# A change to a kernel

A Trainium2 kernel in raw Bass. Each change is traced through the code before it is run; then its result is given, and at the end why.

## The inputs

The reference program's inputs, by name, type and shape:

~~~text
x: float32 [64, 32, 512]
cond_128: float32 [64, 128]
fside_S_0: float32 [32]
L0_cond_W0: float32 [128, 128]
L0_cond_b0: float32 [128]
L0_cond_W1: float32 [128, 128]
L0_cond_b1: float32 [128]
L0_cond_W2: float32 [128, 8]
L0_cond_b2: float32 [8]
L0_cond_weight: float32 [8, 32, 32, 1]
L0_cond_bias_k: float32 [8, 32]
L0_ffn_W_gate: float16 [1792, 512]
L0_ffn_W_up: float16 [1792, 512]
L0_ffn_W_down: float16 [512, 1792]
L1_cond_weight: float32 [32, 8, 9]
L1_cond_c_weight: float32 [32, 128]
L1_ffn_W_base: float32 [512, 512]
L1_ffn_b_base: float32 [512]
L1_ffn_W_router: float32 [8, 512]
L1_ffn_A_stack: float32 [8, 16, 512]
L1_ffn_B_stack: float32 [8, 512, 16]
L2_cond_W0: float32 [128, 128]
L2_cond_b0: float32 [128]
L2_cond_W1: float32 [128, 128]
L2_cond_b1: float32 [128]
L2_cond_W2: float32 [128, 8]
L2_cond_b2: float32 [8]
L2_cond_weight: float32 [8, 32, 32, 1]
L2_cond_bias_k: float32 [8, 32]
L2_ffn_router_weight: float32 [64, 512]
L2_ffn_router_bias: float32 [64]
L2_ffn_expert_bias: float32 [64, 512]
L3_cond_W0: float32 [128, 128]
L3_cond_b0: float32 [128]
L3_cond_W1: float32 [128, 128]
L3_cond_b1: float32 [128]
L3_cond_W2: float32 [128, 8]
L3_cond_b2: float32 [8]
L3_cond_weight: float32 [8, 32, 32, 1]
L3_cond_bias_k: float32 [8, 32]
L3_ffn_weight: float32 [512, 512]
L3_ffn_bias: float32 [512]
L3_ffn_gate_w: float32 [8, 512]
L3_ffn_in_channel_scale: float32 [8, 512]
L3_ffn_out_channel_scale: float32 [8, 512]
~~~

## The kernel

This version passes the check below. Parts that the changes do not touch are left out, as marked.

~~~python
from contextlib import ExitStack
import concourse.bass as bass
from concourse import mybir
F32 = mybir.dt.float32
F32R = mybir.dt.float32r
ALU = mybir.AluOpType
ACT = mybir.ActivationFunctionType
AX = mybir.AxisListType.X
P = 128
D = 512
S = D // P
ROWS = 32
NB = 64
TB = P // ROWS
NT = NB // TB
GT = 4
G = NT // GT
GB = GT * TB
TOK = GT * P
K = 8
# ... lines 21 to 26 left out
E2 = 64
LOWEST = -3.0e38
E3 = 8
NPAD = 96
TAPS, PAD = 9, 4
CB = 3
ds = bass.ds
def build(nc, A, out):
    ctx = ExitStack()
    with ctx:
        def sb(name, shape, dt=F32):
            return ctx.enter_context(nc.sbuf_tensor(name, shape, dt))
        def sem(name):
            return ctx.enter_context(nc.semaphore(name))
# ... lines 41 to 46 left out
        x_all = sb("x_all", [P, NT, D])
        xs = sb("xs", [P, GT, D])
        cT = sb("cT", [P, S, TOK])
        c_hi = sb("c_hi", [P, S, TOK], F32R)
        c_lo = sb("c_lo", [P, S, TOK], F32R)
        with ExitStack() as first:
            def sb0(name, dt):
                return first.enter_context(nc.sbuf_tensor(name, [P, 2, TOK], dt))
            silu, hff, h_hi, h_lo = sb0("silu", F32), sb0("hff", F32), sb0("h_hi", F32R), sb0("h_lo", F32R)
        c_hi_odd = sb("c_hi_odd", [P, S, TOK], F32R)
        c_lo_odd = sb("c_lo_odd", [P, S, TOK], F32R)
        agg = sb("agg", [P, 3, NT, ROWS])
        prod = sb("prod", [P, GT, K, ROWS])
        blk = sb("blk", [P, GT, P])
        bias_bc = sb("bias_bc", [P, TOK])
        pack_a = sb("pack_a", [P, NB + 3 * HID + 6])
        condT, net_w0, net_b = views(pack_a, NB, 3 * HID, 6)
        pack_d = sb("pack_d", [P, 3 * HID + 3 * K])
        net_w1, net_w2 = views(pack_d, 3 * HID, 3 * K)
        pack_b = sb("pack_b", [NB, 3 * K + P + NT * K + ROWS])
        b2, selrep, jmask, fside = views(pack_b, 3 * K, P, NT * K, ROWS)
        pack_c = sb("pack_c", [P, 3 * K * ROWS + 3 * ROWS + TB + P + ROWS])
        wk, kbias, bmask, ident, cwT = views(pack_c, 3 * K * ROWS, 3 * ROWS, TB, P, ROWS)
        wk = wk.rearrange("p (i k o) -> p i k o", i=3, k=K)
        h1 = sb("h1", [P, 3, NB])
        h2 = sb("h2", [P, 3, NB])
        att = sb("att", [NB, 3, K])
        att_m = sb("att_m", [NB, 3, NT * K])
        att_bc = sb("att_bc", [P, 3, NT * K])
        attT = sb("attT", [P, 3, NB])
        btab = sb("btab", [NB, 4, ROWS])
# ... lines 78 to 82 left out
        stat = sb("stat", [P, 4, GT])
        m8 = sb("m8", [P, GT, 8])
        t8 = sb("t8", [P, GT, 8])
        with ExitStack() as first:
            wl0 = first.enter_context(nc.sbuf_tensor("wl0", [P, M, 2 * S * P + D], F32R))
# ... lines 88 to 94 stand in the diff
        bbase = sb("bbase", [P, D])
        hm = sb("hm", [P, GT, P])
# ... lines 97 to 103 stand in the diff
        inc3 = sb("inc3", [P, D])
        outc3 = sb("outc3", [P, D])
        t1 = sb("t1", [P, GT, D])
        osc = sb("osc", [P, GT, D])
        wcat = sb("wcat", [P, GT, P])
        rcat = sb("rcat", [P, GT, P])
        eb_hi = sb("eb_hi", [P, D], F32R)
        eb_lo = sb("eb_lo", [P, D], F32R)
        sgn = sb("sgn", [P, S, D], F32R)
# ... lines 113 to 124 stand in the diff
        s_pack_b = sem("s_pack_b")
        s_pack_c = sem("s_pack_c")
        s_pack_d = sem("s_pack_d")
        s_x = sem("s_x")
# ... lines 129 to 131 left out
        s_weights23 = sem("s_weights23")
# ... lines 133 to 144 left out
        s_mix0 = sem("s_mix0")
        s_blk_half = sem("s_blk_half")
        s_bias_mm = sem("s_bias_mm")
        s_btab = sem("s_btab")
# ... lines 149 to 155 stand in the diff
        s_cT = [sem(f"s_cT{i}") for i in range(4)]
        s_product = [sem(f"s_product{i}") for i in range(4)]
        s_x_new = [sem(f"s_x_new{i}") for i in range(4)]
        s_c_hi = sem("s_c_hi")
        s_c_lo_even = sem("s_c_lo_even")
# ... lines 161 to 170 left out
        s_hm = sem("s_hm")
        s_hm_turned = sem("s_hm_turned")
        s_hmT = sem("s_hmT")
        s_base_bias = sem("s_base_bias")
# ... lines 175 to 189 stand in the diff
        s_rcat = sem("s_rcat")
        s_rcat_turned = sem("s_rcat_turned")
        s_wT3 = sem("s_wT3")
        s_in_scale = sem("s_in_scale")
# ... lines 194 to 199 left out
        s_bias3 = sem("s_bias3")
        s_rescaled = sem("s_rescaled")
        s_tail = sem("s_tail")
# ... lines 203 to 209 stand in the diff
        def _(sp):
            xd = A["x"].rearrange("(j p) n -> p j n", p=P)
            od = out.rearrange("(j p) n -> p j n", p=P)
            sp.dma_start(pack_a[:], A["pack_a"]).then_inc(s_pack_a, 16)
            sp.dma_start(pack_d[:], A["pack_d"]).then_inc(s_pack_d, 16)
# ... lines 215 to 225 stand in the diff
                    sp.wait_ge(s_cond_mm[1], g * GT)
                for s in range(S):
                    for b in range(TB):
# ... lines 229 to 239 stand in the diff
            sp.wait_ge(s_slice[M - 1], 16)
            sp.dma_start(x_all[:], xd).then_inc(s_x, 16)
            sp.dma_start(wconv[:], A["wconv"]).then_inc(s_wconv, 16)
            for g in range(1, G):
                bias(0, g)
                sp.wait_ge(s_cond_mm[0], g * S)
                sp.dma_start(xs[:], xd[:, g * GT:(g + 1) * GT, :]).then_inc(s_staged[0], 16)
                if g == 1:
                    sp.wait_ge(s_pad, 1)
                    regroup(0)
            bias(1, 0)
            sp.wait_ge(s_up, G * M)
# ... lines 252 to 264 stand in the diff
            for g in range(G):
                for j in range(g * GT, (g + 1) * GT):
                    sp.wait_ge(s_x_new[3], j + 1)
                    if j == NT - 1:
                        sp.wait_ge(s_tail, 1)
                    sp.dma_start(od[:, j, :], x_all[:, j, :]).then_inc(s_out, 16)
            sp.wait_ge(s_out, 16 * NT)
        @block.gpsimd
        def _(pool):
            pool.memset(stg[:, :, 0:P + 2:P + 1], 0.0).then_inc(s_pad, 1)
            def weights(m0, m1):
                for m in range(m0, m1):
                    pool.dma_start(wl0[:, m, :], A["wl0"][m]).then_inc(s_slice[m], 16)
# ... lines 278 to 282 left out
            def mix(i, q):
                a = att_bc[:, i, q * GT * K:(q + 1) * GT * K].rearrange("p (j k) -> p j k", k=K)
                step(pool.tensor_tensor(prod[:], a.unsqueeze(3).broadcast_to([P, GT, K, ROWS]),
                                        wk[:, i].unsqueeze(1).broadcast_to([P, GT, K, ROWS]), ALU.mult))
                for n in (4, 2):
                    step(pool.tensor_tensor(prod[:, :, 0:n], prod[:, :, 0:n], prod[:, :, n:2 * n], ALU.add))
                step(pool.tensor_tensor(agg[:, i, q * GT:(q + 1) * GT], prod[:, :, 0], prod[:, :, 1], ALU.add))
            def split_c(g):
                for s in (0, 2):
                    pool.wait_ge(s_c_hi, S * g + s + 1)
                    pool.tensor_tensor(c_lo[:, s], cT[:, s], c_hi[:, s].bitcast(F32), ALU.subtract).then_inc(s_c_lo_even, 1)
            def block_diagonal(l, g):
                if not isinstance(g, int) or g > 0:
                    pool.wait_ge(s_cond_mm[l], g * S)
                elif l > 0:
                    pool.wait_ge(s_cond_mm[{2: 0, 3: 2}[l]], G * S)
                pool.tensor_tensor(blk[:].rearrange("p j (b o) -> p j b o", b=TB),
                                   agg[:, COND[l], ds(g * GT, GT)].unsqueeze(2).broadcast_to([P, GT, TB, ROWS]),
                                   bmask.unsqueeze(1).unsqueeze(3).broadcast_to([P, GT, TB, ROWS]),
                                   ALU.mult).then_inc(s_blk[l], 1)
# ... lines 303 to 306 left out
            pool.tensor_tensor(terms.rearrange("p (b o) -> p b o", o=ROWS),
                               attT[:, 0, 0:GB].unsqueeze(2).broadcast_to([P, GB, ROWS]),
                               kbias[:, 0:ROWS].unsqueeze(1).broadcast_to([P, GB, ROWS]), ALU.mult).then_inc(s_terms, 1)
# ... lines 310 to 317 left out
            with pool.Fori(1, G) as g:
                block_diagonal(0, g)
                split_c(g)
            block_diagonal(2, 0)
            def base_bias(g):
                pool.wait_ge(s_weights1, 64)
                pool.wait_ge(s_staged[1], STG * (g + 1))
                xg = x_all[:, ds(g * GT, GT), :]
# ... lines 326 to 332 stand in the diff
            pool.tensor_tensor(eb_lo[:], eb2[:], eb_hi[:].bitcast(F32), ALU.subtract).then_inc(s_w_lo, 1)
            pool.wait_ge(s_w_lo, 1)
            for n, (w, src) in enumerate(((in_w, inc3), (out_w, outc3))):
                pool.tensor_tensor(w[half:P], src[half:P], w[half:P].bitcast(F32), ALU.subtract).then_inc(s_w_lo, 1)
                pool.wait_ge(s_w_lo, n + 2)
# ... lines 338 to 353 stand in the diff
                    pool.wait_ge(s_scaled_hi, S * g + s + 1)
                    pool.tensor_tensor(lo[:, s], cT[:, s], hi[:, s].bitcast(F32), ALU.subtract).then_inc(s_scaled_lo_even, 1)
            def bias_3(g):
                pool.wait_ge(s_cond_mm[3], S * (g + 1))
                xg = x_all[:, g * GT:(g + 1) * GT, :]
                pool.tensor_tensor(xg, xg, bias3[:].unsqueeze(1).broadcast_to([P, GT, D]), ALU.add).then_inc(s_bias3, 1)
            def finish_3(g, js):
                pool.wait_ge(s_bias3, g + 1)
                for j in js:
                    pool.wait_ge(s_rescaled, g * GT + j + 1)
                    xg = x_all[:, g * GT + j, :]
                    pool.tensor_tensor(xg, xg, t1[:, j], ALU.add).then_inc(s_x_new[3], 1)
            block_diagonal(3, 1)
            split_x(0)
            bias_3(0)
            for g in range(G - 1):
                if g + 2 < G:
                    block_diagonal(3, g + 2)
# ... lines 372 to 377 left out
            pool.tensor_tensor(x_all[:, NT - 1, 0:D // 2], x_all[:, NT - 1, 0:D // 2], t1[:, GT - 1, 0:D // 2],
                               ALU.add).then_inc(s_x_new[3], 1)
        @block.tensor
        def _(pe):
            def mm(o, l, r, start=True, stop=True):
                return pe.matmul(o, l, r, start=start, stop=stop)
            def cols(j):
                return slice(j * P, (j + 1) * P)
            pe.wait_ge(s_pack_a, 16)
            for i in range(3):
                mm(bank(i)[:, 0:NB], net_w0[:, i * HID:(i + 1) * HID], condT).then_inc(s_mlp, 1)
            pe.wait_ge(s_pack_d, 16)
            for i in range(3):
                pe.wait_ge(s_gelu, i + 1)
                mm(bank(3 + i)[:, 0:NB], net_w1[:, i * HID:(i + 1) * HID], h1[:, i]).then_inc(s_mlp, 1)
            for i in range(3):
                pe.wait_ge(s_gelu, 3 + i + 1)
                mm(bank(6)[0:NB, i * K:(i + 1) * K], h2[:, i], net_w2[:, i * K:(i + 1) * K]).then_inc(s_mlp, 1)
            pe.wait_ge(s_set, 2)
            for n in range(5):
                mm(bank(7)[:, 0:P], ones[:], ones[:])
            pe.wait_ge(s_att, 7)
            mm(bank(3)[:, 0:NT * K], selrep, att_m[:, 0]).then_inc(s_att_spread, 1)
            pe.wait_ge(s_pack_c, 16)
            pe.transpose(bank(0)[:, 0:NB], att_m[:, 0], ident[0:NB, 0:NB]).then_inc(s_att_turned, 1)
            pe.wait_ge(s_att, 9)
            mm(bank(2)[:, 0:2 * NT * K], selrep, att_m[:, 1:3].rearrange("b i n -> b (i n)")).then_inc(s_att_spread, 1)
            for i in (1, 2):
                ins = pe.transpose(bank(1)[:, (i - 1) * NB:i * NB], att_m[:, i], ident[0:NB, 0:NB])
            ins.then_inc(s_att_turned, 1)
            pe.wait_ge(s_terms, 1)
            mm(bank(0), ones[:], terms).then_inc(s_bias0, 1)
            def nothing():
# ... lines 411 to 422 stand in the diff
                for s, b in enumerate(banks):
                    before[s]()
                    cond_chunk(l, g, s, b)
            def gate_up(g, m):
# ... lines 427 to 431 left out
                for u, done in ((0, s_gate), (1, s_up)):
# ... lines 433 to 436 left out
                    for c, s in passes:
# ... lines 438 to 441 left out
                        first, last = s == 0 and c is c_hi, s == S - 1 and c is c_lo
                        ins = mm(bank(b + u), wl0[:, m, cols(u * S + s)], c[:, s], first, last)
                    ins.then_inc(done, 1)
            def down(g, m):
                pe.wait_ge(s_h_lo, g * M + m + 1)
                w = wl0[:, m, 2 * S * P:2 * S * P + D]
                for j in range(GT):
                    mm(bank(j), h_hi[:, m % 2, cols(j)], w, start=m == 0, stop=False)
                    ins = mm(bank(j), h_lo[:, m % 2, cols(j)], w, start=False, stop=m == M - 1)
                    if m == M - 1:
                        ins.then_inc(s_product[0], 1)
            def conv(g, j):
                if j == 0:
                    pe.wait_ge(s_staged[1], STG * (g + 1))
                for b in range(TB):
                    for c in range(CB):
                        ins = mm(bank(4 + j)[:, cols(b)], stg[:, j * TB + b, c:c + P], wconv[:, c],
                                 start=c == 0, stop=c == CB - 1)
                ins.then_inc(s_cond_mm[1], 1)
            def layer0(g, more):
# ... lines 462 to 466 left out
                if more:
                    cond(0, g + 1, UPPER, [nothing, nothing, lambda: pe.wait_ge(s_h, g * M + M), nothing])
# ... lines 469 to 475 left out
            pe.wait_ge(s_staged[0], 16)
            for ready, js in ((s_blk_half, (0, 1)), (s_blk[0], (2, 3))):
                pe.wait_ge(ready, 1)
                for s in range(S):
                    for j in js:
                        ins = mm(bank(4 + s)[:, cols(j)], xs[:, j, cols(s)], blk[:, j])
                    if 3 in js:
                        ins.then_inc(s_cond_mm[0], 1)
            pe.wait_ge(s_attT, 2)
            for l, i in COND.items():
                mm(bank(1)[0:NB, l * ROWS:(l + 1) * ROWS], attT[:, i], kbias[:, i * ROWS:(i + 1) * ROWS])
            mm(bank(1)[0:NB, ROWS:2 * ROWS], condT, cwT).then_inc(s_bias_mm, 1)
            with pe.Fori(0, G - 1) as g:
                layer0(g, True)
            layer0(G - 1, False)
            def lora_a_router(g):
                pe.wait_ge(s_weights1, 64)
                pe.wait_ge(s_cT[1], GT * g + GT)
                for j in range(GT):
                    for s in range(S):
                        ins = mm(bank(4 + j)[:, 0:AR], cT[:, s, cols(j)], war[:, s], s == 0, s == S - 1)
                ins.then_inc(s_lora_a, 1)
            def base(g):
                for j in range(GT):
                    for s in range(S):
                        mm(bank(j), cT[:, s, cols(j)], wbase[:, s], s == 0, False)
            def turn_hm(g):
                for j in range(GT):
                    ins = pe.transpose(bank(4)[:, cols(j)], hm[:, j], ident)
                ins.then_inc(s_hm_turned, 1)
            def lora_b(g):
                pe.wait_ge(s_hmT, g + 1)
                for j in range(GT):
                    mm(bank(j), hmT[:, cols(j)], wlb[:], False, True).then_inc(s_product[1], 1)
            def layer1(g, more):
                base(g)
                pe.wait_ge(s_hm, g + 1)
                if more:
                    for j in range(GT - 1):
                        conv(g + 1, j)
                    pe.wait_ge(s_cT[1], GT * (g + 1) + 1)
                    turn_hm(g)
                    conv(g + 1, GT - 1)
                    lora_b(g)
                    lora_a_router(g + 1)
                else:
# ... lines 522 to 560 stand in the diff
                    for s in range(S):
                        ins = mm(bank(4)[:, j * P:j * P + NPAD], cT[:, s, cols(j)], wr3[:, s], s == 0, s == S - 1)
                ins.then_inc(s_router3, 1)
            def sign_product(g, j, chunks=range(S)):
                hi, lo = halves(g)
                if chunks[0] == 0:
                    pe.wait_ge(s_osc, GT * g + j + 1)
                passes = [(part, s) for s in chunks for part in (hi, lo)]
                if j == 0:
                    passes = [(part, s) for part in (hi, lo) for s in chunks]
                for part, s in passes:
# ... lines 572 to 575 left out
                    first, last = s == 0 and part is hi, s == S - 1 and part is lo
                    ins = mm(bank(j), part[:, s, cols(j)], sgn[:, s], first, last)
                if last:
                    ins.then_inc(s_product[3], 1)
            def turn_routing(g):
                pe.wait_ge(s_rcat, g + 1)
                for j in range(GT):
                    ins = pe.transpose(bank(5)[:, cols(j)], rcat[:, j], ident)
# ... lines 584 to 595 stand in the diff
            def cond3(g):
                cond(3, g, UPPER, [(lambda s=s: pe.wait_ge(s_scaled, S * (g - 1) + s + 1)) for s in range(S)])
            lora_a_router(0)
            pe.wait_ge(s_x_new[0], G * GT)
# ... lines 600 to 609 stand in the diff
            turn_routing(0)
            in_scales(0)
            out_scales(0, (0, 1))
# ... lines 613 to 631 left out
        def _(act):
            def copy(o, i):
                return act.activation(o, i, ACT.Copy)
            act.dma_start(pack_b[:], A["pack_b"]).then_inc(s_pack_b, 16)
# ... lines 636 to 638 left out
            for n, dst in enumerate((h1, h2)):
                for i in range(3):
                    at = 3 * n + i
                    act.wait_ge(s_mlp, at + 1)
                    act.activation(dst[:, i], bank(at)[:, 0:NB], ACT.Gelu, bias=net_b[:, at:at + 1]).then_inc(s_gelu, 1)
            act.wait_ge(s_att, 3)
            act.activation(att[:], att[:], ACT.Exp).then_inc(s_aexp, 1)
# ... lines 646 to 651 left out
            copy(bias_bc[:], bank(0)).then_inc(s_bias_bc[0], 16)
            copy(att_bc[:, 1:3].rearrange("p i n -> p (i n)"), bank(2)[:, 0:2 * NT * K]).then_inc(s_att_bc, 1)
            act.wait_ge(s_mix0, 3)
            copy(att_bc[:, 0], bank(3)[:, 0:NT * K]).then_inc(s_att_bc, 1)
            def split_c(g):
                for s in range(S):
                    act.wait_ge(s_cT[0], S * g + s + 1)
                    copy(c_hi[:, s], cT[:, s]).then_inc(s_c_hi, 1)
            def layer0(g, more):
# ... lines 661 to 666 left out
                if more:
                    split_c(g + 1)
            split_c(0)
            act.wait_ge(s_bias_mm, 1)
            copy(btab[:].rearrange("b l o -> b (l o)"), bank(1)[0:NB, 0:4 * ROWS]).then_inc(s_btab, 1)
# ... lines 672 to 678 stand in the diff
            act.activation(sgn[:], wsg[:], ACT.Sign).then_inc(s_w_hi, 1)
            def exp(s_ready, s_done, g, width):
                act.wait_ge(s_ready, g + 1)
                act.activation(ex[:, :, 0:width], lg[:, :, 0:width], ACT.Exp).then_inc(s_done, 1)
            with act.Fori(0, G) as g:
# ... lines 684 to 706 stand in the diff
                copy(wT[:], bank(5)).then_inc(s_wT3, 1)
                def high(n):
                    act.wait_ge(s_scaled, S * g + n + 1)
                    copy(halves(g)[0][:, n], cT[:, n]).then_inc(s_scaled_hi, 1)
# ... lines 711 to 721 left out
        def _(dve):
            def tt(o, a, b, op):
                return dve.tensor_tensor(o, a, b, op)
# ... lines 725 to 729 left out
            tt(flat, bank(6)[0:NB, 0:3 * K], b2, ALU.add).then_inc(s_att, 1)
            dve.wait_ge(s_att, 1)
            dve.tensor_reduce(st0[:, 0], att[:], AX, ALU.max).then_inc(s_att, 1)
            dve.wait_ge(s_att, 2)
            tt(att[:], att[:], st0[:, 0].unsqueeze(2).broadcast_to([NB, 3, K]), ALU.subtract).then_inc(s_att, 1)
            dve.wait_ge(s_aexp, 1)
            dve.tensor_reduce(st0[:, 0], att[:], AX, ALU.add).then_inc(s_att, 1)
            dve.wait_ge(s_att, 4)
            dve.reciprocal(st0[:, 1], st0[:, 0]).then_inc(s_att, 1)
            dve.wait_ge(s_att, 5)
            tt(att[:], att[:], st0[:, 1].unsqueeze(2).broadcast_to([NB, 3, K]), ALU.mult).then_inc(s_att, 1)
            dve.wait_ge(s_att, 6)
            for i in range(3):
                tt(att_m[:, i].rearrange("b (j k) -> b j k", k=K), jmask.rearrange("b (j k) -> b j k", k=K),
                   att[:, i].unsqueeze(1).broadcast_to([NB, NT, K]), ALU.mult).then_inc(s_att, 1)
            dve.wait_ge(s_pack_c, 16)
            dve.wait_ge(s_att_spread, 1)
            for n in range(2):
                js = slice(n * GT // 2, (n + 1) * GT // 2)
                a = bank(3)[:, 0:GT * K].rearrange("p (j k) -> p j k", k=K)[:, js]
                half = [P, GT // 2, K, ROWS]
                tt(prod0[:, js], a.unsqueeze(3).broadcast_to(half), wk[:, 0].unsqueeze(1).broadcast_to(half),
                   ALU.mult).then_inc(s_mix0, 1)
                dve.wait_ge(s_mix0, 2 * n + 1)
                dve.tensor_reduce(agg[:, 0, js], prod0[:, js].rearrange("p j k o -> p j o k"), AX, ALU.add).then_inc(s_mix0, 1)
                dve.wait_ge(s_mix0, 2 * n + 2)
# ... lines 756 to 766 stand in the diff
                for j in range(GT):
                    dve.wait_ge(s_cond_mm[1], GT * g + j + 1)
                    o = cT[:, :, j * P:(j + 1) * P].rearrange("p s (b o) -> p b s o", o=ROWS)
                    tt(o, bank(4 + j).rearrange("p (b s o) -> p b s o", b=TB, s=S),
                       v[:, j * TB:(j + 1) * TB].unsqueeze(2).broadcast_to([P, TB, S, ROWS]), ALU.add).then_inc(s_cT[1], 1)
            def residual(l, g):
                for j in range(GT):
                    dve.wait_ge(s_product[l], GT * g + j + 1)
                    xt = x_all[:, ds(g * GT + j, 1), :]
                    tt(xt, xt, bank(j).unsqueeze(1), ALU.add).then_inc(s_x_new[l], 1)
            def split_c(g):
                for s in (1, 3):
                    dve.wait_ge(s_c_hi, S * g + s + 1)
                    tt(c_lo[:, s], cT[:, s], c_hi[:, s].bitcast(F32), ALU.subtract).then_inc(s_c_lo_odd, 1)
            def layer0(g, more):
                for m in range(M):
# ... lines 783 to 785 left out
                    tt(hff[:, m % 2], silu[:, m % 2], bank(5 + 2 * (m % 2)), ALU.mult).then_inc(s_h, 1)
                    dve.wait_ge(s_h_hi, n + 1)
                    tt(h_lo[:, m % 2], hff[:, m % 2], h_hi[:, m % 2].bitcast(F32), ALU.subtract).then_inc(s_h_lo, 1)
                if more:
                    cond(0, g + 1, UPPER)
# ... lines 791 to 795 left out
            cond(0, 0, UPPER)
            split_c(0)
            dve.wait_ge(s_btab, 1)
            tt(btab[:, 1], btab[:, 1], fside, ALU.add).then_inc(s_btab, 1)
            with dve.Fori(0, G - 1) as g:
                layer0(g, True)
            layer0(G - 1, False)
            def bc(v, n):
                return v.unsqueeze(2).broadcast_to([P, GT, n])
            def alone():
                dve.memset(scrap[:], 0.0)
            def linker(base, per, g):
                n = [0]
                def link(ins, apart=False):
                    n[0] += 1
                    ins.then_inc(s_dve_step, 1)
                    dve.wait_ge(s_dve_step, base + per * g + n[0])
                    if apart:
# ... lines 814 to 820 stand in the diff
                link = linker(0, PER1, g)
                e, c = ex[:, :, 0:E1], lg[:, :, 0:E1]
                head = ps[:, 4:8, E1 * RANK:AR]
                dve.wait_ge(s_lora_a, g + 1)
                link(dve.tensor_reduce(stat[:, 0], head, AX, ALU.max))
                tt(c, head, bc(stat[:, 0], E1), ALU.subtract).then_inc(s_shifted1, 1)
                dve.wait_ge(s_exp1, g + 1)
                alone()
                for j in range(GT):
                    ins = dve.max(m8[:, j], ex[:, j, 0:E1])
                link(ins)
                link(dve.tensor_copy(t8[:, :, 0:TOP1], m8[:, :, 0:TOP1]), True)
                for j in range(GT):
                    ins = dve.match_replace(rest[:, j, 0:E1], t8[:, j], ex[:, j, 0:E1], 0.0)
                link(ins)
                link(tt(stat[:, 1], m8[:, :, 0], m8[:, :, 1], ALU.add))
                link(tt(c, e, rest[:, :, 0:E1], ALU.subtract))
                link(dve.reciprocal(stat[:, 2], stat[:, 1]))
                link(dve.tensor_scalar(stat[:, 2], stat[:, 2], LORA_SCALE, None, ALU.mult))
                link(tt(c, c, bc(stat[:, 2], E1), ALU.mult))
                assert link.count[0] == PER1
                h = ps[:, 4:8, 0:E1 * RANK].rearrange("p j (e r) -> p j e r", r=RANK)
                tt(hm[:].rearrange("p j (e r) -> p j e r", r=RANK), h,
                   c.unsqueeze(3).broadcast_to([P, GT, E1, RANK]), ALU.mult).then_inc(s_hm, 1)
            dve.memset(t8[:], -1.0).then_inc(s_set, 1)
            dve.wait_ge(s_set, 3)
            with dve.Fori(0, G - 1) as g:
# ... lines 848 to 851 left out
            route1(G - 1)
            cond(2, 0, SPARING)
            dve.wait_ge(s_base_bias, G)
# ... lines 855 to 895 stand in the diff
                lt = bank(4).rearrange("p (j e) -> p j e", j=GT)[:, :, 0:E3]
                e = ex[:, :, 0:E3]
                link(dve.tensor_reduce(stat[:, 0], lt, AX, ALU.max))
                tt(lg[:, :, 0:E3], lt, bc(stat[:, 0], E3), ALU.subtract).then_inc(s_shifted3, 1)
                dve.wait_ge(s_exp3, g + 1)
                link(dve.tensor_reduce(stat[:, 1], e, AX, ALU.add))
                link(dve.reciprocal(stat[:, 2], stat[:, 1]))
                link(tt(e, e, bc(stat[:, 2], E3), ALU.mult))
                r4 = rcat[:].rearrange("p j (q k) -> p j q k", q=4)
                for q in (0, 2):
                    ins = dve.tensor_copy(r4[:, :, q, 0:E3].bitcast(F32R), e)
                link(ins)
                link(tt(r4[:, :, 1, 0:E3], e, r4[:, :, 0, 0:E3], ALU.subtract))
                assert link.count[0] == PER3
                tt(r4[:, :, 3, 0:E3], e, r4[:, :, 0, 0:E3], ALU.subtract).then_inc(s_rcat, 1)
            def scale_in(g, chunks):
                for s in chunks:
                    dve.wait_ge(s_in_scale, S * g + s + 1)
                    tt(cT[:, s], cT[:, s], bank(4 + s if g else IN_BANKS0[s]), ALU.mult).then_inc(s_scaled, 1)
            def split_x(g, s):
                hi, lo = halves(g)
                dve.wait_ge(s_scaled_hi, S * g + s + 1)
                tt(lo[:, s], cT[:, s], hi[:, s].bitcast(F32), ALU.subtract).then_inc(s_scaled_lo_odd, 1)
            def scale_out(g, js):
                for j in js:
                    dve.wait_ge(s_product[3], GT * g + j + 1)
                    if g:
                        dve.wait_ge(s_x_new[3], GT * (g - 1) + j + 1)
                    tt(t1[:, j], osc[:, j], bank(j), ALU.mult).then_inc(s_rescaled, 1)
            def cond3(g, chunks):
                dve.wait_ge(s_bias_bc[3], 16 * (g + 1))
                for s in chunks:
# ... lines 928 to 934 stand in the diff
                route3(g)
                if g:
                    scale_out(g - 1, range(1, GT - 1))
# ... lines 938 to 950 left out
            tt(x_all[:, NT - 1, D // 2:D], x_all[:, NT - 1, D // 2:D], t1[:, GT - 1, D // 2:D], ALU.add).then_inc(s_tail, 1)
def kernel(**inputs):
# ... lines 953 to 956 left out
    def cols(a):
        return a.reshape(*a.shape[:-1], P, S).swapaxes(-1, -2).reshape(a.shape)
    def rows(a):
        return a.reshape(P, S, a.shape[-1])
    def everywhere(a):
        return np.broadcast_to(a, (P, *a.shape))
# ... lines 963 to 969 left out
    b2 = np.broadcast_to(np.concatenate([v[c + "b2"] for c in conds]), (NB, 3 * K))
# ... lines 971 to 1022 left out
~~~

## The check

Each version is built for the chip and then run in the instruction-level simulator with its race detector on. The run must end, and the outputs must be finite and agree with the reference within bounds. A version can fail by a data race, a semaphore race, a deadlock, NaN or inf, wrong values, a read of memory that it has not written, or a refusal by the build. The simulator fills memory that was never written with NaN and refuses most reads of bytes that still belong to an earlier tile.

## Change 1, to the kernel above

~~~diff
--- before.py
+++ after.py
@@ -88,7 +88,6 @@
         lg = sb("lg", [P, GT, E2])
         ex = sb("ex", [P, GT, E2])
         rest = sb("rest", [P, GT, E2])
-        logit = sb("logit", [P, GT, E2])
         war = sb("war", [P, S, AR])
         wbase = sb("wbase", [P, S, D])
         wlb = sb("wlb", [P, D])
@@ -97,7 +96,6 @@
         hmT = sb("hmT", [P, TOK])
         wr2 = sb("wr2", [P, S, NPAD])
         wr3 = sb("wr3", [P, S, NPAD])
-        rb2 = sb("rb2", [P, E2])
         eb2 = sb("eb2", [P, D])
         wsg = sb("wsg", [P, S, D])
         bias3 = sb("bias3", [P, D])
@@ -113,12 +111,22 @@
         in_w = sb("in_w", [P, D], F32R)
         out_w = sb("out_w", [P, D], F32R)
         wT = sb("wT", [P, TOK], F32R)
+        bias_odd = sb("bias_odd", [P, TOK])
+        lgT2 = sb("lgT2", [P, 2 * P])
+        rbT = sb("rbT", [P, 1])
+        nmax = sb("nmax", [P, GT])
+        tsum = sb("tsum", [P, 2, GT])
+        etop = sb("etop", [P, GT, K])
         bias_dram = nc.dram_tensor("bias_dram", (NB, 4, ROWS), F32).ap()
         ps = ctx.enter_context(nc.psum_tensor("ps", [P, 8, 512], F32))
         def bank(i):
             return ps[:, i, :]
         def halves(g):
             return (c_hi_odd, c_lo_odd) if g % 2 else (c_hi, c_lo)
+        def cT2(g):
+            return xs if g % 2 else cT
+        def bias_of(l, g):
+            return bias_odd if l >= 2 and g % 2 else bias_bc
         terms = silu[:, 0]
         prod0 = hff[:].rearrange("p b (j k o) -> p (b j) k o", k=K, o=ROWS)
         s_pack_a = sem("s_pack_a")
@@ -149,7 +157,7 @@
         s_bias_dram = sem("s_bias_dram")
         s_dve_step = sem("s_dve_step")
         s_pool_step = sem("s_pool_step")
-        s_staged = [sem(f"s_staged{i}") for i in range(4)]
+        s_staged = [sem(f"s_staged{i}") for i in range(2)]
         s_bias_bc = [sem(f"s_bias_bc{i}") for i in range(4)]
         s_blk = [sem(f"s_blk{i}") for i in range(4)]
         s_cond_mm = [sem(f"s_cond_mm{i}") for i in range(4)]
@@ -175,15 +183,17 @@
         s_w_hi = sem("s_w_hi")
         s_w_lo = sem("s_w_lo")
         s_router2 = sem("s_router2")
+        s_lgT2 = sem("s_lgT2")
+        s_logits2 = sem("s_logits2")
+        s_tsum = sem("s_tsum")
         s_shifted2 = sem("s_shifted2")
         s_exp2 = sem("s_exp2")
         s_wcat = sem("s_wcat")
         s_share = sem("s_share")
         s_wcat_turned = sem("s_wcat_turned")
         s_wT2 = sem("s_wT2")
-        s_c_back = sem("s_c_back")
         s_t1 = sem("s_t1")
-        s_t1_added = sem("s_t1_added")
+        s_x_pool2 = sem("s_x_pool2")
         s_router3 = sem("s_router3")
         s_shifted3 = sem("s_shifted3")
         s_exp3 = sem("s_exp3")
@@ -203,7 +213,9 @@
         s_out = sem("s_out")
         block = ctx.enter_context(nc.Block())
         COND = {0: 0, 2: 1, 3: 2}
+        DVE2, POOLED = (0, 1), (2, 3)
         UPPER, SPARING = [4, 5, 6, 7], [5, 6, 7, 5]
+        LOADS23 = 16 * 9
         IN_BANKS0, EARLY, LATE = [4, 5, 2, 3], (2, 3), (0, 1)
         STG = 16 * S * TB
         @block.sync
@@ -215,11 +227,19 @@
             sp.dma_start(pack_c[:], A["pack_c"]).then_inc(s_pack_c, 16)
             sp.dma_start(xs[:], xd[:, 0:GT, :]).then_inc(s_staged[0], 16)
             def bias(l, g):
-                if l > 0 or g > 0:
+                if l >= 2:
+                    if g == 0 and l == 2:
+                        sp.wait_ge(s_cT[1], G * S)
+                    elif l == 3 and g < 2:
+                        sp.wait_ge(s_cT[2], (G - 1 + g) * S)
+                    elif g >= 2:
+                        sp.wait_ge(s_cT[l], (g - 1) * S)
+                elif l > 0 or g > 0:
                     before, done = (l, g * S) if g else (l - 1, G * S)
                     sp.wait_ge(s_cT[before], done)
                 src = bias_dram[g * GB:(g + 1) * GB, l, :].unsqueeze(0).broadcast_to([P, GB, ROWS])
-                sp.dma_start(bias_bc[:].rearrange("p (b o) -> p b o", o=ROWS), src).then_inc(s_bias_bc[l], 16)
+                dst = bias_of(l, g)
+                sp.dma_start(dst[:].rearrange("p (b o) -> p b o", o=ROWS), src).then_inc(s_bias_bc[l], 16)
             def regroup(g):
                 sp.wait_ge(s_x_new[0], (g + 1) * GT)
                 if g:
@@ -229,11 +249,6 @@
                         src = x_all[b * ROWS:(b + 1) * ROWS, g * GT:(g + 1) * GT, s * P:(s + 1) * P]
                         dst = stg[s * ROWS:(s + 1) * ROWS, b:GB:TB, 1:P + 1]
                         sp.dma_start(dst, src).then_inc(s_staged[1], 16)
-            def stage(g):
-                before, done = (2, g * S) if g else (0, G * S)
-                sp.wait_ge(s_cond_mm[before], done)
-                sp.wait_ge(s_x_new[1], (g + 1) * GT)
-                sp.dma_start(xs[:], x_all[:, g * GT:(g + 1) * GT, :]).then_inc(s_staged[2], 16)
             sp.wait_ge(s_btab, 2)
             sp.dma_start(bias_dram, btab[:]).then_inc(s_bias_dram, 16)
             sp.wait_ge(s_bias_dram, 16)
@@ -252,13 +267,14 @@
             for dst, src in ((war, "war"), (wbase, "wbase"), (bbase, "bbase"), (wlb, "wlb")):
                 sp.dma_start(dst[:], A[src]).then_inc(s_weights1, 16)
             for dst, src in ((eb2, "eb2"), (inc3, "inc3"), (outc3, "outc3"), (wsg, "wsg"),
-                             (wr2, "wr2"), (rb2, "rb2"), (wr3, "wr3"), (bias3, "bias3")):
+                             (wr2, "wr2"), (wr3, "wr3"), (bias3, "bias3")):
                 sp.dma_start(dst[:], A[src]).then_inc(s_weights23, 16)
+            for h in range(2):
+                sp.dma_start(rbT[h * E2:(h + 1) * E2], A["rb2"][0:1, :].rearrange("o e -> e o")).then_inc(s_weights23, 16)
             for g in range(1, G):
                 regroup(g)
                 bias(1, g)
             for g in range(G):
-                stage(g)
                 bias(2, g)
             for g in range(G):
                 bias(3, g)
@@ -326,7 +342,7 @@
                 pool.tensor_tensor(xg, xg, bbase[:].unsqueeze(1).broadcast_to([P, GT, D]),
                                    ALU.add).then_inc(s_base_bias, 1)
             base_bias(0)
-            pool.wait_ge(s_weights23, 16 * 8)
+            pool.wait_ge(s_weights23, LOADS23)
             pool.wait_ge(s_w_hi, 4)
             half = P // 2
             pool.wait_ge(s_base_bias, 1)
@@ -338,16 +354,16 @@
             with pool.Fori(1, G) as g:
                 base_bias(g)
             def add_scaled(g):
-                pool.wait_ge(s_staged[2], (g + 1) * 16)
-                for j in range(GT):
-                    pool.wait_ge(s_t1, g * GT + j + 1)
-                    xg = x_all[:, ds(g * GT + j, 1), :]
-                    pool.tensor_tensor(xg, xg, t1[:, j:j + 1, :], ALU.add).then_inc(s_t1_added, 1)
-            with pool.Fori(1, G) as g:
-                block_diagonal(2, g)
-                add_scaled(g - 1)
-            block_diagonal(3, 0)
-            add_scaled(G - 1)
+                for n, j in enumerate(POOLED):
+                    pool.wait_ge(s_t1, g * len(POOLED) + n + 1)
+                    xg = x_all[:, g * GT + j, :]
+                    pool.tensor_tensor(xg, xg, t1[:, j], ALU.add).then_inc(s_x_pool2, 1)
+            for g in range(G):
+                if g + 1 < G:
+                    block_diagonal(2, g + 1)
+                else:
+                    block_diagonal(3, 0)
+                add_scaled(g)
             def split_x(g):
                 hi, lo = halves(g)
                 for s in (0, 2):
@@ -411,12 +427,17 @@
                 pass
             def cond_chunk(l, g, s, b):
                 for j in range(GT):
-                    x = x_all[:, g * GT + j, cols(s)] if l == 3 else xs[:, j, cols(s)]
+                    x = x_all[:, g * GT + j, cols(s)] if l >= 2 else xs[:, j, cols(s)]
                     ins = mm(bank(b)[:, cols(j)], x, blk[:, j])
                 ins.then_inc(s_cond_mm[l], 1)
+            def x2_ready(g):
+                pe.wait_ge(s_x_new[2], len(DVE2) * (g + 1))
+                pe.wait_ge(s_x_pool2, len(POOLED) * (g + 1))
             def cond(l, g, banks, before):
                 if l == 3:
-                    pe.wait_ge(s_x_new[2], GT * (g + 1))
+                    x2_ready(g)
+                elif l == 2:
+                    pe.wait_ge(s_x_new[1], GT * (g + 1))
                 else:
                     pe.wait_ge(s_staged[l], 16 * (g + 1))
                 pe.wait_ge(s_blk[l], g + 1)
@@ -522,39 +543,51 @@
                     cond(2, 0, SPARING, [nothing, nothing, nothing, lambda: (turn_hm(g), pe.wait_ge(s_cT[2], 1))])
                     lora_b(g)
                     pe.wait_ge(s_w_lo, 3)
-                    pe.wait_ge(s_weights23, 16 * 8)
+                    pe.wait_ge(s_weights23, LOADS23)
                     router2(0)
                 pe.wait_ge(s_x_new[1], GT * (g + 1))
             def router2(g):
                 pe.wait_ge(s_cT[2], S * (g + 1))
-                for j in range(GT):
-                    for s in range(S):
-                        ins = mm(bank(4)[:, j * P:j * P + NPAD], cT[:, s, cols(j)], wr2[:, s], s == 0, s == S - 1)
+                for s in range(S):
+                    c = cT2(g)[:, s].rearrange("p (a h n) -> p h a n", a=2, h=2)
+                    for h in range(2):
+                        ins = mm(bank(4)[h * E2:(h + 1) * E2, 0:2 * P], wr2[:, s, 0:E2], c[:, h], s == 0, s == S - 1)
                 ins.then_inc(s_router2, 1)
+            def turn_logits2(g):
+                pe.wait_ge(s_lgT2, g + 1)
+                for a in range(2):
+                    ins = pe.transpose(bank(4)[:, (2 + a) * P:(3 + a) * P], lgT2[:, cols(a)], ident)
+                ins.then_inc(s_logits2, 1)
             def turn_weights(g):
                 pe.wait_ge(s_wcat, g + 1)
                 for j in range(GT):
                     ins = pe.transpose(bank(4)[:, cols(j)], wcat[:, j], ident)
                 ins.then_inc(s_wcat_turned, 1)
-            def layer2(g, more):
-                for j in range(GT):
+            def c_back(g, js):
+                for j in js:
+                    if g and j in DVE2:
+                        pe.wait_ge(s_x_new[2], len(DVE2) * (g - 1) + DVE2.index(j) + 1)
+                    elif g:
+                        pe.wait_ge(s_t1, len(POOLED) * (g - 1) + POOLED.index(j) + 1)
                     for s in range(S):
-                        ins = pe.transpose(bank(j)[:, cols(s)], cT[:, s, cols(j)], ident)
-                    ins.then_inc(s_c_back, 1)
-                l, h = (2, g + 1) if more else (3, 0)
-                cond(l, h, SPARING, [nothing, nothing, nothing,
-                                      lambda: (turn_weights(g), pe.wait_ge(s_cT[l], S * h + 1))])
+                        pe.matmul(bank(j)[:, cols(s)], cT2(g)[:, s, cols(j)], ident, start=s == 0, stop=False,
+                                  is_transpose=True)
+            def layer2(g):
+                l, h = (2, g + 1) if g + 1 < G else (3, 0)
+                cond(l, h, SPARING, [nothing, lambda: turn_logits2(g), nothing,
+                                     lambda: pe.wait_ge(s_cT[l], S * h + 1)])
+                c_back(g, DVE2)
+                turn_weights(g)
+                c_back(g, POOLED)
                 pe.wait_ge(s_wT2, g + 1)
                 for j in range(GT):
-                    pe.wait_ge(s_t1, GT * g + j + 1)
-                    mm(bank(j), wT[:, cols(j)], eb_hi[:], True, False)
+                    mm(bank(j), wT[:, cols(j)], eb_hi[:], False, False)
                     mm(bank(j), wT[:, cols(j)], eb_lo[:], False, True).then_inc(s_product[2], 1)
-                if more:
+                if g + 1 < G:
                     router2(g + 1)
                 else:
                     pe.wait_ge(s_w_hi, 4)
                     router3(0)
-                pe.wait_ge(s_x_new[2], GT * (g + 1))
             def router3(g):
                 pe.wait_ge(s_cT[3], S * (g + 1))
                 for j in range(GT):
@@ -584,12 +617,16 @@
                 ins.then_inc(s_rcat_turned, 1)
             def in_scales(g):
                 pe.wait_ge(s_wT3, g + 1)
+                if g == 0:
+                    pe.wait_ge(s_t1, len(POOLED) * G)
                 for s in range(S):
                     mm(bank(4 + s if g else IN_BANKS0[s]), in_w[:, cols(s)], wT[:]).then_inc(s_in_scale, 1)
             def out_scales(g, js=range(GT)):
                 for j in js:
                     if g == 0 and j in IN_BANKS0:
                         pe.wait_ge(s_scaled, IN_BANKS0.index(j) + 1)
+                    elif g == 0:
+                        pe.wait_ge(s_x_new[2], len(DVE2) * G)
                     if g:
                         pe.wait_ge(s_rescaled, GT * (g - 1) + j + 1)
                     mm(bank(j), wT[:, cols(j)], out_w[:]).then_inc(s_out_scale, 1)
@@ -600,10 +637,9 @@
             with pe.Fori(0, G - 1) as g:
                 layer1(g, True)
             layer1(G - 1, False)
-            with pe.Fori(0, G - 1) as g:
-                layer2(g, True)
-            layer2(G - 1, False)
-            pe.wait_ge(s_x_new[2], 2 * GT)
+            for g in range(G):
+                layer2(g)
+            x2_ready(1)
             pe.wait_ge(s_blk[3], 2)
             for s in EARLY:
                 cond_chunk(3, 1, s, 4 + s)
@@ -672,7 +708,7 @@
             with act.Fori(0, G - 1) as g:
                 layer0(g, True)
             layer0(G - 1, False)
-            act.wait_ge(s_weights23, 16 * 8)
+            act.wait_ge(s_weights23, LOADS23)
             act.wait_ge(s_product[0], G * GT)
             for dst, src in ((eb_hi, eb2), (in_w, inc3), (out_w, outc3)):
                 copy(dst[:], src[:]).then_inc(s_w_hi, 1)
@@ -684,23 +720,29 @@
                 exp(s_shifted1, s_exp1, g, E1)
                 act.wait_ge(s_hm_turned, g + 1)
                 copy(hmT[:], bank(4)).then_inc(s_hmT, 1)
-            def scaled(g, j):
-                act.wait_ge(s_c_back, GT * g + j + 1)
-                act.activation(t1[:, j], bank(j), ACT.Copy, scale=stat[:, 3, j:j + 1]).then_inc(s_t1, 1)
-            def layer2(g, more):
-                exp(s_shifted2, s_exp2, g, E2)
-                act.wait_ge(s_share, g + 1)
-                scaled(g, 0)
-                scaled(g, 1)
+            def layer2(g):
+                lt = bank(4)[:, 2 * P:4 * P].rearrange("p (j e) -> p j e", j=GT)
+                act.wait_ge(s_router2, g + 1)
+                act.activation(lgT2[:], bank(4)[:, 0:2 * P], ACT.Identity, bias=rbT[:]).then_inc(s_lgT2, 1)
+                act.wait_ge(s_shifted2, g + 1)
+                for j in range(GT):
+                    ins = act.activation(ex[:, j], lt[:, j], ACT.Exp, bias=nmax[:, j:j + 1],
+                                         accum_out=tsum[:, 1, j:j + 1])
+                ins.then_inc(s_exp2, 1)
+                for j in range(GT):
+                    ins = act.activation(etop[:, j], m8[:, j], ACT.Exp, bias=nmax[:, j:j + 1],
+                                         accum_out=tsum[:, 0, j:j + 1])
+                ins.then_inc(s_tsum, 1)
                 act.wait_ge(s_wcat_turned, g + 1)
                 copy(wT[:], bank(4)).then_inc(s_wT2, 1)
-                scaled(g, 2)
-                scaled(g, 3)
-                if more:
-                    act.wait_ge(s_t1_added, GT * (g + 1))
-            with act.Fori(0, G - 1) as g:
-                layer2(g, True)
-            layer2(G - 1, False)
+                act.wait_ge(s_share, g + 1)
+                if g:
+                    act.wait_ge(s_x_pool2, len(POOLED) * g)
+                for j in POOLED:
+                    act.wait_ge(s_product[2], GT * g + j + 1)
+                    act.activation(t1[:, j], bank(j), ACT.Copy, scale=stat[:, 3, j:j + 1]).then_inc(s_t1, 1)
+            for g in range(G):
+                layer2(g)
             for g in range(G):
                 exp(s_shifted3, s_exp3, g, E3)
                 act.wait_ge(s_rcat_turned, g + 1)
@@ -756,11 +798,13 @@
                 half = [P, GT // 2, TB, ROWS]
                 tt(blk[:, js].rearrange("p j (b o) -> p j b o", b=TB), agg[:, 0, js].unsqueeze(2).broadcast_to(half),
                    bmask.unsqueeze(1).unsqueeze(3).broadcast_to(half), ALU.mult).then_inc(s_blk_half if n == 0 else s_blk[0], 1)
-            def cond(l, g, banks):
-                dve.wait_ge(s_bias_bc[l], 16 * (g + 1))
-                for s in range(S):
+            def cond(l, g, banks, chunks=range(S)):
+                dst = cT2(g) if l == 2 else cT
+                if chunks[0] == 0:
+                    dve.wait_ge(s_bias_bc[l], 16 * (g + 1))
+                for s in chunks:
                     dve.wait_ge(s_cond_mm[l], S * g + s + 1)
-                    tt(cT[:, s], bank(banks[s]), bias_bc[:], ALU.add).then_inc(s_cT[l], 1)
+                    tt(dst[:, s], bank(banks[s]), bias_of(l, g)[:], ALU.add).then_inc(s_cT[l], 1)
             def cond1(g):
                 dve.wait_ge(s_bias_bc[1], 16 * (g + 1))
                 v = bias_bc[:].rearrange("p (b o) -> p b o", o=ROWS)
@@ -814,7 +858,7 @@
                         alone()
                 link.count = n
                 return link
-            PER1, PER2, PER3 = 9, 6, 6
+            PER1, PER2, PER3 = 9, 5, 6
             base2 = PER1 * G
             base3 = base2 + PER2 * G
             def route1(g):
@@ -855,41 +899,42 @@
             residual(1, G - 1)
             def route2(g):
                 link = linker(base2, PER2, g)
-                dve.wait_ge(s_router2, g + 1)
-                lt = bank(4).rearrange("p (j e) -> p j e", j=GT)[:, :, 0:E2]
-                link(tt(logit[:], lt, rb2[:].unsqueeze(1).broadcast_to([P, GT, E2]), ALU.add), True)
-                for j in range(GT):
-                    ins = dve.max(m8[:, j], logit[:, j])
+                lt = bank(4)[:, 2 * P:4 * P].rearrange("p (j e) -> p j e", j=GT)
+                dve.wait_ge(s_logits2, g + 1)
+                for j in range(GT):
+                    ins = dve.max(m8[:, j], lt[:, j])
                 link(ins)
-                tt(lg[:], logit[:], bc(m8[:, :, 0], E2), ALU.subtract).then_inc(s_shifted2, 1)
-                for j in range(GT):
-                    ins = dve.match_replace(rest[:, j], m8[:, j], logit[:, j], LOWEST)
+                dve.tensor_scalar(nmax[:], m8[:, :, 0], -1.0, None, ALU.mult).then_inc(s_shifted2, 1)
+                for j in range(GT):
+                    ins = dve.match_replace(rest[:, j], m8[:, j], lt[:, j], LOWEST)
                 link(ins)
-                link(tt(rest[:], rest[:], logit[:], ALU.not_equal))
                 dve.wait_ge(s_exp2, g + 1)
-                dve.tensor_reduce(stat[:, 1], ex[:], AX, ALU.add)
-                link(tt(lg[:], ex[:], rest[:], ALU.mult))
-                dve.reciprocal(stat[:, 2], stat[:, 1])
-                dve.tensor_reduce(stat[:, 0], lg[:], AX, ALU.add)
-                link(dve.tensor_copy(wcat[:, :, 0:E2].bitcast(F32R), lg[:]))
-                tt(stat[:, 3], stat[:, 0], stat[:, 2], ALU.mult).then_inc(s_share, 1)
-                tt(wcat[:, :, E2:2 * E2], lg[:], wcat[:, :, 0:E2], ALU.subtract).then_inc(s_wcat, 1)
+                link(dve.scalar_tensor_tensor(lg[:], rest[:], LOWEST, ex[:], ALU.is_equal, ALU.mult))
+                dve.wait_ge(s_tsum, g + 1)
+                link(dve.reciprocal(stat[:, 0:2], tsum[:]))
+                link(tt(wcat[:, :, 0:E2].bitcast(F32R), lg[:], bc(stat[:, 0], E2), ALU.mult))
+                for j in range(GT):
+                    ins = dve.scalar_tensor_tensor(wcat[:, j, E2:2 * E2], lg[:, j], stat[:, 0, j:j + 1], wcat[:, j, 0:E2],
+                                                   ALU.mult, ALU.subtract)
+                ins.then_inc(s_wcat, 1)
+                tt(stat[:, 3], tsum[:, 0], stat[:, 1], ALU.mult).then_inc(s_share, 1)
+                dve.wait_ge(s_share, g + 1)
                 assert link.count[0] == PER2
             def final2(g):
-                for j in range(GT):
+                for n, j in enumerate(DVE2):
                     dve.wait_ge(s_product[2], GT * g + j + 1)
-                    dve.wait_ge(s_t1_added, GT * g + j + 1)
-                    xt = x_all[:, ds(g * GT + j, 1), :]
-                    dve.scalar_tensor_tensor(xt, bank(j).unsqueeze(1), stat[:, 2, j:j + 1], xt, ALU.mult,
+                    xt = x_all[:, g * GT + j, :]
+                    dve.scalar_tensor_tensor(xt, bank(j), stat[:, 3, j:j + 1], xt, ALU.mult,
                                              ALU.add).then_inc(s_x_new[2], 1)
-            with dve.Fori(0, G - 1) as g:
+            for g in range(G):
+                last = g + 1 == G
+                l, h = (3, 0) if last else (2, g + 1)
+                cond(l, h, SPARING, (0,))
                 route2(g)
-                cond(2, g + 1, SPARING)
+                if last:
+                    dve.memset(rcat[:], 0.0)
+                cond(l, h, SPARING, (1, 2, 3))
                 final2(g)
-            route2(G - 1)
-            dve.memset(rcat[:], 0.0)
-            cond(3, 0, SPARING)
-            final2(G - 1)
             def route3(g):
                 link = linker(base3, PER3, g)
                 dve.wait_ge(s_router3, g + 1)
@@ -928,7 +973,8 @@
                     n = (EARLY + LATE).index(s) if g == 1 else s
                     dve.wait_ge(s_cond_mm[3], S * g + n + 1)
                     dve.wait_ge(s_scaled_lo_odd if s % 2 else s_scaled_lo_even, 2 * (g - 1) + s // 2 + 1)
-                    tt(cT[:, s], bank(4 + s), bias_bc[:], ALU.add).then_inc(s_cT[3], 1)
+                    tt(cT[:, s], bank(4 + s), bias_of(3, g)[:], ALU.add).then_inc(s_cT[3], 1)
+            dve.wait_ge(s_x_pool2, len(POOLED) * G)
             for g in range(G):
                 if g:
                     scale_out(g - 1, range(1))
~~~

### Trace

1. Hunks in order.
- Buffers: `logit` and `rb2` go. `bias_odd`, `lgT2`, `rbT`, `nmax`, `tsum`, `etop` come, with `cT2(g)` (xs when odd, cT when even) and `bias_of`.
- Semaphores: `s_staged` shrinks to 2. `s_lgT2`, `s_logits2`, `s_tsum`, `s_x_pool2` are added; `s_c_back` and `s_t1_added` go.
- SP: new wait rules in `bias` for l>=2, `stage` removed, `rbT` loads added, LOADS23 = 144.
- Pool: `add_scaled` covers j = 2,3 only, and the loop is unrolled.
- PE: layer 2 reads x_all directly. `router2` output is transposed in bank 4, then `turn_logits2`, `c_back` into banks 0-3, and products accumulate on top.
- ACT: bias add into lgT2, Exp straight from bank 4, `accum_out`, t1 from banks 2,3.
- DVE: `cond` takes chunks; `route2`, `final2` and the loop are rewritten, with PER2 = 5.

2. Constants. NT = 16, GT = 4, G = 4, S = 4. The weights23 loads are 7 from the list plus 2 for rbT, 9*16 = 144, and every waiter uses LOADS23. Links in route2: max, match_replace, scalar_tensor_tensor, reciprocal, wcat multiply = 5, equal to PER2. `stage` alone incremented `s_staged[2]`, and its Pool wait and the PE wait in `cond` for l = 2 are gone too. The added columns are bias_odd 2048 B, lgT2 1024 B and small ones, against 1280 B removed. Left-out allocations prevent a total.

3. Layout of the new router. `"p (a h n) -> p h a n"` gives token tile j = 2a+h. Output rows h*64+e, columns a*128+n, fill [128, 256]. Transposing `lgT2[:, cols(a)]` to bank 4 columns (2+a)*128 gives (a,h,e), which read as `(j e)` has j = 2a+h. The start flags for h = 0 and h = 1 clear separate quadrants, so neither clears the other's sum. rbT holds the 64 biases twice, matching the rows.

4. Does accumulating on a transpose hold? `start=s == 0` clears bank j's bits; s = 1..3 write clear columns and set their bits. The Trainium skill's PSUM page says an fp32 transpose did set the bits on trn2. So `mm(bank(j), wT..., eb_hi, False, False)` adds. Algebra: the bank is c + (lg/top)·eb, scaled by `stat[:, 3]` = top/all, giving c·share + lg·eb/all, as before. The `rest == LOWEST` mask picks the eight replaced entries.

5. Is cT2 reused too soon? Trip g=0: DVE writes xs for group 1; the last xs readers were layer 0 chunks, already waited by `s_cond_mm[0]`. Trip g=1: DVE writes cT, read by c_back(0) and router2(0); final2(0) waited for `s_product[2]` >= 1, and PE starts and completes matmuls in order. Trip g=3: `cond(3,0)` writes cT while layer2(3) reads xs. Distinct buffers settle it.

6. Could layer 2 deadlock? PE layer2(0): chunk 0 to bank 5, chunk 1 after `turn_logits2(0)`, which needs lgT2 from ACT, which needs router2(0), already issued. Chunk 3 needs `s_cT[2]` >= 5; DVE does chunk 0 before route2. PE then waits for wcat, then s_wT2; ACT waits for wcat_turned before s_wT2. Pool makes block_diagonal(2,g+1) before add_scaled(g). The middle trip g=2 repeats this; the last trip takes l=3,h=0 with x2_ready(0), met since trip 0. No cycle appears.

7. Banks 0-3 on reuse: c_back(g) waits `s_x_new[2]` for 0,1 and `s_t1` for 2,3. After layer 2, `in_scales(0)` waits s_t1 >= 8 before banks 2,3, and `out_scales(0,(0,1))` waits s_x_new[2] >= 8. t1 is protected by `s_x_pool2` >= 2g. These are ordered.

8. Bias buffers by bytes. bias(2,0) waits `s_cT[1]` >= 16; bias(2,1) writes fresh bias_odd with no wait; bias(2,2) waits s_cT[2] >= 4; bias(2,3) >= 8; bias(3,0) >= 12; bias(3,1) >= 16; bias(3,2) waits s_cT[3] >= 4; bias(3,3) >= 8. Each buffer's previous reader has finished before the overwrite, so no write-after-read fault on the bytes.

9. But what of the counts on `s_bias_bc[2]`? SP issues bias(2,0), then bias(2,1) at once: for l=2, g=1 none of the three branches `g == 0 and l == 2`, `l == 3 and g < 2`, `g >= 2` is taken. Both do `.then_inc(s_bias_bc[l], 16)` on the same semaphore. DVE's cond(2,0) does `dve.wait_ge(s_bias_bc[l], 16 * (g + 1))`, i.e. >= 16. Nothing puts bias(2,1)'s increments after that wait, nor after bias(2,0)'s completion. The skill's DMA page says two DMAs in flight sharing a semaphore let the later one's engine completions fill the count, and that one issuing queue gives no FIFO completion. Value 16 can be made of parts of both.

10. Does this repeat? bias(2,2) needs s_cT[2] >= 4, reached with bias(2,1) possibly still in flight, while cond(2,1) waits >= 32. bias(3,0) and bias(3,1) wait only on s_cT[2] 12 and 16, so the wait >= 16 on s_bias_bc[3] has the same ambiguity. The old rule, `done = (l, g * S)`, made DMA g follow the consumer of DMA g-1, so the one-in-flight property was lost exactly here.

11. Second suspicion: bank 4 between ACT and DVE. DVE signals `s_shifted2` from the nmax instruction and goes straight to `match_replace(rest[:, j], m8[:, j], lt[:, j], LOWEST)`, reading bank 4. ACT, released by s_shifted2, runs `act.activation(ex[:, j], lt[:, j], ACT.Exp...)` on the same bank and quadrants. Nothing orders them until s_exp2. The PSUM page counts reads against reads as a collision. Earlier, match_replace read SBUF `logit`. So this is a genuine bank conflict too, met in route2(0).

12. stat and m8 reuse: DVE's next stat[:,3] write follows s_tsum of the next trip, which ACT raises after its t1 reads of this trip. m8 is rewritten only after s_tsum was waited. These close.

13. Weighing. Two faults stand: the shared count on `s_bias_bc[2]`, met at cond(2,0) at the end of layer 1, and the read-read conflict on bank 4, met later in route2(0). The first comes earlier in the program and rests on issue order with no intervening wait. The forecast is a semaphore race reported on `s_bias_bc[2]`, with the bank 4 conflict as the next candidate.

Verdict before the run: it fails with a semaphore race (chance of passing: 10 in 100).

### Result

The version failed with a semaphore race.

~~~text
SemaphoreRace: DVE (I-3120) waits for semaphore $145 s_bias_bc2 >= 16, which can be met by SP (I-169) (incremented it to 16) and also by SP (I-170) (incremented it to 32): on hardware the wait may pass after either.
~~~

## Trying a fix

Steps 9 and 10 found this fault: I-169 and I-170 are `bias(2, 0)` and `bias(2, 1)`, and I-3120 is the wait for 16 in `cond(2, 0)`. Each later DMA must follow the earlier one's full count on `s_bias_bc[l]`, in layer 3 too.

~~~diff
--- before.py
+++ after.py
@@ -239,4 +239,6 @@
                     sp.wait_ge(s_cT[before], done)
                 src = bias_dram[g * GB:(g + 1) * GB, l, :].unsqueeze(0).broadcast_to([P, GB, ROWS])
+                if l >= 2 and g:
+                    sp.wait_ge(s_bias_bc[l], 16 * g)
                 dst = bias_of(l, g)
                 sp.dma_start(dst[:].rearrange("p (b o) -> p b o", o=ROWS), src).then_inc(s_bias_bc[l], 16)
~~~

Every increment beyond 16 * g is now ordered after the increments counted by the wait for 16 * g, in both layers. The added wait depends only on a DMA already issued, so it adds no deadlock, and `bias_odd` is still filled ahead of its use. The reads of bank 4 by ACT and DVE in step 11 stay as they are and remain the main risk, should the check object to them. Chance of passing: 77 in 100.

The patched version failed with a data race.

~~~text
PsumBankConflict: PSUM bank conflict (core 0): Activation READ(ps) and the earlier DVE READ(ps) both use PSUM bank 4, partitions 0-31, and nothing orders them: the earlier instruction is DVE instruction #293 and engine Activation is only synchronized with DVE instructions through #289. Two engines may not access one 2048-byte PSUM bank within the same 32-partition quadrant at the same time, reads included and whether or not their bytes overlap (here partitions 0-127 on DVE and 0-127 on Activation): the bank is one single-ported RAM per partition and the hardware does not arbitrate. On trn2 the NEFF runs to completion and NRT reports TRAINIUM_NC_ERROR_TYPE_PSUM_COLLISION (NRT_EXEC_COMPLETED_WITH_ERR, code 1004), a colliding read can return corrupted data and a colliding Activation or DVE write is mostly dropped; measured for every pairing of a PE write, an Activation read or write and a DVE read or write in one block, clean across quadrants and across banks. Order the two with a semaphore wait, or put them on different banks. (neuron-cc's scheduler fences such pairs, in a pass concour
~~~

### A second try, on top of the first

The first fault is gone; another that it hid now shows, the one step 11 found. The message, cut at its end, says that DVE #293 and an Activation instruction both read PSUM bank 4, with Activation synchronized only through DVE #289. Counted from the code, #289 fits the `tensor_scalar` into `nmax` that raises `s_shifted2`, and #290 to #293 the four `match_replace` calls after it, each reading `lt[:, j]`. Released by `s_shifted2`, ACT runs `Exp` on its own `lt[:, j]` in bank 4. The change set this off by passing `lt` where both engines formerly read SBUF. `s_shifted2` has to follow every DVE read of the bank. Moving `nmax` behind the linked `match_replace` calls supplies that; holding those calls for `s_exp2` would also do, but the move needs no new wait.

~~~diff
--- before.py
+++ after.py
@@ -907,8 +907,8 @@
                     ins = dve.max(m8[:, j], lt[:, j])
                 link(ins)
-                dve.tensor_scalar(nmax[:], m8[:, :, 0], -1.0, None, ALU.mult).then_inc(s_shifted2, 1)
                 for j in range(GT):
                     ins = dve.match_replace(rest[:, j], m8[:, j], lt[:, j], LOWEST)
                 link(ins)
+                dve.tensor_scalar(nmax[:], m8[:, :, 0], -1.0, None, ALU.mult).then_inc(s_shifted2, 1)
                 dve.wait_ge(s_exp2, g + 1)
                 link(dve.scalar_tensor_tensor(lg[:], rest[:], LOWEST, ex[:], ALU.is_equal, ALU.mult))
~~~

The link waits for the last `match_replace`, so `nmax` and its increment follow all DVE reads of bank 4, and ACT's `Exp` follows them. The five links and their counts stay, and no wait on ACT moves ahead of them, so no deadlock arises. PE writes bank 4 again only after `s_wcat`, behind `s_exp2`. What remains is a later fault in layer 2 or 3 that this stop concealed, such as the accumulation onto transposes. Chance of passing: 82 in 100.

The patched version passed the check.

The pass confirms that both reported faults are gone in the simulator; it settles nothing about the chip. The patch cures both and keeps the two buffers and the reads from bank 4. It gives up some overlap: within layer 2 and within layer 3, one bias load is no longer in flight with the next, and `match_replace` no longer overlaps ACT's `Exp`. A load of layer 3 may still be in flight with one of layer 2, since they count on different semaphores. "must follow" in the first try is too strong: it holds for one shared semaphore whose intermediate value a consumer waits for, but separate even and odd semaphores would also do. The second try suggests that holding `match_replace` for `s_exp2` would need a new wait; moving the existing `dve.wait_ge(s_exp2, g + 1)` ahead of those calls would be enough.

## Why change 1 failed

The Trainium skill's page "DMA: Bandwidth & Descriptors" gives the first rule: DMAs in flight that share a semaphore can satisfy a wait before the earlier has landed. Before the change, `before, done = (l, g * S) if g else (l - 1, G * S)` held load g until `cond` had consumed load g-1. A chip could be harmed too: DVE could add stale bytes of `bias_bc`.

The second rule is stated by the message and by the skill's page "PSUM — Partial Sum Buffer": two engines may not access one bank in the same quadrant at once, reads included. Before the change, the SBUF tensors `logit` and `lg` kept `match_replace` and `Exp` off bank 4. Not run on a chip.

The trace in hindsight. The forecast was right. Step 9 decided it, by finding the missing wait for l=2, g=1 and the shared count of 16; step 10 rightly named what had protected the old order and carried the fault to layer 3. Step 11 was right as well: its bank 4 conflict, hidden at first, stopped the second run. Step 13 ranked the two in the order in which the runs reported them. Step 2's space total rested on left-out allocations and was left open; the build's acceptance answers that the buffers fit. The patched version keeps the router layout and the accumulation over the transpose, so its pass bears out steps 3 and 4 in the simulator.

To carry over. When a change double-buffers a DMA destination and drops the wait between consecutive loads, check that the loads now in flight together do not increment one semaphore whose intermediate value a consumer waits for. When it moves an operand from SBUF to PSUM, check that no other engine reads that bank at the same time.
